# Re-ordering the two sweep boundaries: PSUM bank assignment of the second-sweep chunks and main tiles, and the waits and instruction order around them

A Trainium2 kernel in raw Bass, reviewed for correctness before it was run.

## The reference

~~~python
import numpy as np
import jax
import jax.numpy as jnp
def _softmax(x, axis=-1):
    return jax.nn.softmax(x, axis=axis)
def _gelu(x):
    return jax.nn.gelu(x, approximate=True)
def _silu(x):
    return jax.nn.silu(x)
def _sigmoid(x):
    return jax.nn.sigmoid(x)
def _layernorm(x, axis=-1, eps=1e-05):
    m = jnp.mean(x, axis=axis, keepdims=True)
    v = jnp.var(x, axis=axis, keepdims=True)
    return (x - m) / jnp.sqrt(v + eps)
def _scatter_add(tgt, idx, src, axis=0):
    return tgt.at[idx].add(src)
def _segment_sum(src, seg, n):
    return jax.ops.segment_sum(src, seg, n)
kernel_name = 'mk_adaln_ffn_d1_seqx_r4_1817b6'
def setup_inputs(seed: int=0):
    np.random.seed(seed)
    _w = jnp.asarray
    def _rec_inputs():
        import jax
        import jax.numpy as jnp
        _rk = jax.random.key(seed)
        x = -0.000125 + 0.9999 * jax.random.normal(jax.random.fold_in(_rk, 1), (8, 256, 1024), jnp.float32)
        _lenS = 256 - jax.random.randint(jax.random.fold_in(_rk, 7), (8,), 0, max(1, 256 // 4) + 1, jnp.int32)
        _lenS2 = 256 - jax.random.randint(jax.random.fold_in(_rk, 8), (8,), 0, max(1, 256 // 4) + 1, jnp.int32)
        itok_B_0_7 = jax.random.randint(jax.random.fold_in(_rk, 11), (8,), 0, 8, jnp.int32)
        return (x, itok_B_0_7)
    x, itok_B_0_7 = _rec_inputs()
    def _L0_cond_setup():
        import jax, jax.numpy as jnp
        import numpy as np
        TOP_K = 2
        LANG_BIAS = 5.0
        SCALING = 32.0 / 16.0
        LANGUAGE_PAD_ID = -1
        key = jax.random.key(seed)
        ks = jax.random.split(key, 6)
        B, T, D, O, E, R = (4, 512, 1024, 1024, 8, 16)
        x = jax.random.normal(ks[0], (B, T, D), dtype=jnp.float32)
        language_ids = jax.random.randint(ks[1], (B,), 0, E).astype(jnp.int64)
        W = jax.random.normal(ks[2], (O, D), dtype=jnp.float32) * (1.0 / np.sqrt(D))
        Wr = jax.random.normal(ks[3], (E, D), dtype=jnp.float32) * (1.0 / np.sqrt(D))
        A = jax.random.normal(ks[4], (E, R, D), dtype=jnp.float32) * (1.0 / np.sqrt(D))
        Bm = jax.random.normal(ks[5], (O, R), dtype=jnp.float32) * 0.0
        Bm = jnp.broadcast_to(Bm, (E, O, R)) + jax.random.normal(ks[5], (E, O, R), dtype=jnp.float32) * 0.02
        return {'x': x, 'language_ids': language_ids, 'W': W, 'Wr': Wr, 'A': A, 'B': Bm}
    _L0_cond_all = _L0_cond_setup()
    _L0_cond_in = {k: v for k, v in _L0_cond_all.items() if k in ('W', 'Wr', 'A', 'B')}
    del _L0_cond_all
    def _L0_ffn_setup():
        import jax, jax.numpy as jnp
        import numpy as np
        IN_F = 1024
        OUT_F = 1024
        N_CLUSTERS = 64
        THRESHOLD = 0.01
        TEMPERATURE = 0.1
        BATCH, SEQ = (4, 512)
        key = jax.random.key(seed)
        k1, k2, k3, k4, k5 = jax.random.split(key, 5)
        s = 1.0 / np.sqrt(IN_F)
        return {'input': jax.random.normal(k1, (BATCH, SEQ, IN_F), dtype=jnp.float32), 'weight': jax.random.normal(k2, (OUT_F, IN_F), dtype=jnp.float32) * s, 'bias': jax.random.uniform(k3, (OUT_F,), dtype=jnp.float32, minval=-s, maxval=s), 'centroids': jax.random.normal(k4, (N_CLUSTERS, IN_F), dtype=jnp.float32) * s, 'assignments': jax.random.randint(k5, (OUT_F,), 0, N_CLUSTERS, dtype=jnp.int32)}
    _L0_ffn_all = _L0_ffn_setup()
    _L0_ffn_in = {k: v for k, v in _L0_ffn_all.items() if k in ('weight', 'bias', 'centroids', 'assignments')}
    del _L0_ffn_all
    return {'x': x, 'itok_B_0_7': itok_B_0_7, 'L0_cond_W': _L0_cond_in['W'], 'L0_cond_Wr': _L0_cond_in['Wr'], 'L0_cond_A': _L0_cond_in['A'], 'L0_cond_B': _L0_cond_in['B'], 'L0_ffn_weight': _L0_ffn_in['weight'], 'L0_ffn_bias': _L0_ffn_in['bias'], 'L0_ffn_centroids': _L0_ffn_in['centroids'], 'L0_ffn_assignments': _L0_ffn_in['assignments']}
def reference(x, itok_B_0_7, L0_cond_W, L0_cond_Wr, L0_cond_A, L0_cond_B, L0_ffn_weight, L0_ffn_bias, L0_ffn_centroids, L0_ffn_assignments):
    import jax
    import jax.numpy as jnp
    def _L0_cond_ref(x, language_ids, W, Wr, A, B):
        import jax, jax.numpy as jnp
        import numpy as np
        TOP_K = 2
        LANG_BIAS = 5.0
        SCALING = 32.0 / 16.0
        LANGUAGE_PAD_ID = -1
        base = jnp.einsum('btd,od->bto', x, W)
        E = Wr.shape[0]
        logits = jnp.einsum('btd,ed->bte', x.astype(jnp.float32), Wr.astype(jnp.float32))
        expert_targets = language_ids
        valid = expert_targets >= 0
        tgt = jnp.where(valid, expert_targets, 0)
        bias = jax.nn.one_hot(tgt, E, dtype=logits.dtype) * LANG_BIAS
        bias = jnp.where(valid[:, None], bias, 0.0)
        logits = logits + bias[:, None, :]
        topw, topi = jax.lax.top_k(logits, TOP_K)
        weights = jax.nn.softmax(topw, axis=-1)
        gates = jnp.sum(jax.nn.one_hot(topi, E, dtype=weights.dtype) * weights[..., None], axis=-2)
        gates = gates.astype(x.dtype)
        h = jnp.einsum('btd,erd->bter', x, A)
        lora_out = jnp.einsum('bter,bte,eor->bto', h, gates, B)
        return base + SCALING * lora_out
    def _L0_ffn_ref(input, weight, bias, centroids, assignments):
        import jax, jax.numpy as jnp
        import numpy as np
        IN_F = 1024
        OUT_F = 1024
        N_CLUSTERS = 64
        THRESHOLD = 0.01
        TEMPERATURE = 0.1
        BATCH, SEQ = (4, 512)
        shape = input.shape
        x = input.reshape(-1, shape[-1])
        dots = jax.nn.softmax(x @ centroids.T / TEMPERATURE, axis=-1)
        hits = dots > THRESHOLD
        query_sel = jnp.any(hits, axis=1)
        cluster_sel = jnp.any(hits, axis=0)
        row_sel = cluster_sel[assignments]
        dense = x @ weight.T + bias
        out = jnp.where(query_sel[:, None] & row_sel[None, :], dense, jnp.zeros((), dense.dtype))
        return out.reshape(*shape[:-1], -1)
    x = x + _L0_ffn_ref(_L0_cond_ref(x, itok_B_0_7, L0_cond_W, L0_cond_Wr, L0_cond_A, L0_cond_B), L0_ffn_weight, L0_ffn_bias, L0_ffn_centroids, L0_ffn_assignments)
    return x
_drawn_inputs = setup_inputs
def setup_inputs(seed=0):
    import zlib
    import numpy as np
    out = dict(_drawn_inputs(seed))
    spreads = {}
    factors = {'L0_cond_Wr': 4.992, 'L0_ffn_bias': 4.394}
    for name, (base, spread) in spreads.items():
        noise = np.random.default_rng([zlib.crc32(name.encode()), seed]).standard_normal(out[name].shape)
        drawn = base * np.exp(spread * noise) if base else spread * noise
        out[name] = jnp.asarray(drawn.astype(out[name].dtype))
    for name, factor in factors.items():
        out[name] = (out[name] * factor).astype(out[name].dtype)
    return out
~~~

## The kernel before

This version passed the check below.

Parts that the change does not touch are left out, as marked.

~~~python
from contextlib import ExitStack
import concourse.bass as bass
from concourse import mybir
ALU = mybir.AluOpType
ACT = mybir.ActivationFunctionType
AX_X = mybir.AxisListType.X
F32 = mybir.dt.float32
F32R = mybir.dt.float32r
BF16 = mybir.dt.bfloat16
I32 = mybir.dt.int32
U32 = mybir.dt.uint32
P = 128
HALF = 512
LANG_BIAS = 5.0
SCALING = 2.0
THRESHOLD = 0.01
TEMPERATURE = 0.1
def adaln_ffn_kernel(nc, x, ids, W, Wr, A, B, V, bias, cent, assign, out):
    NB, S, D = x.shape
    O = W.shape[0]
    E, R, _ = A.shape
    C = cent.shape[0]
    FO = V.shape[0]
    ER = E * R
    T = NB * S
    NT = T // P
    NPAIR = NT // 2
    KD = D // P
    KO = O // P
    KG = KD + 1
    AW = ER + E
    AWG = AW + C
    F1 = HALF - C
    F2 = FO - F1
    CH = F2 // 2
    V1_TURNS, V2_TURNS = 4, KD - 2
    V1_ROWS, V2_ROWS = F1 // V1_TURNS, F2 // V2_TURNS
    TURN_V2 = V1_TURNS
    TURN_A = TURN_V2 + V2_TURNS
    TURN_PAIR = TURN_A + 1
    G_BASE = [(KG + 1) // 2, KG // 2]
    assert S == 2 * P and ER == P and KD == KO == NPAIR == 8 and FO == 2 * HALF and C < P and E <= 8
    x_t = x.rearrange("b s d -> (b s) d")
    out_t = out.rearrange("b s d -> (b s) d")
    W_t = W.rearrange("(p j) d -> p j d", j=KO)
    B_t = B.rearrange("e (p j) r -> p e (j r)", j=KO)
    xt_dram = nc.dram_tensor("xt_scratch", [NT * P, D], F32, kind="Internal").ap()
    def b_view(raw):
        return raw[:].rearrange("p (e a) b -> p e (a b)", e=E)
    def b_raw_view(raw):
        return raw[:].rearrange("p e (j r) -> p j e r", r=R)
    def b_split_view(split):
        return split[:].rearrange("p j (e r) -> p j e r", r=R)
    with ExitStack() as ctx:
        def sb(name, shape, dt, stack=ctx):
            return stack.enter_context(nc.sbuf_tensor(name, shape, dt))
        def sem(name):
            return ctx.enter_context(nc.semaphore(name))
# ... lines 59 to 122 left out
        ps_turn = ctx.enter_context(nc.psum_tensor("ps_turn", [P, 2, HALF], F32))
        ps_aw = ctx.enter_context(nc.psum_tensor("ps_aw", [P, 2, HALF], F32))
        ps_out = ctx.enter_context(nc.psum_tensor("ps_out", [P, 2, FO], F32))
# ... lines 126 to 156 left out
        hgt_lo_done = sem("hgt_lo_done")
        hgt_stored = sem("hgt_stored")
        logits_ready = sem("logits_ready")
        soft = sem("soft")
# ... lines 161 to 177 left out
        ROUTER_STEPS = 13
        SOFT_STEPS = 7
        block = ctx.enter_context(nc.Block())
        @block.sync
        def _(sp):
            def load_w(buf, visit, d):
                if not (isinstance(visit, int) and visit == 0):
                    sp.wait_ge(w_hi_done[buf], visit)
                    sp.wait_ge(w_lo_done[buf], visit)
                if d is None:
                    sp.dma_start(b_view(wraw[buf]), B_t).then_inc(w_landed[buf], 16)
                else:
                    sp.dma_start(wraw[buf][:], W_t[:, :, bass.ts(d, P)]).then_inc(w_landed[buf], 16)
            def load_x(buf, tile):
                sp.dma_start(xraw[buf][:], x_t[bass.ts(tile, P), :]).then_inc(x_landed[buf], 16)
            sp.dma_start(cent_raw[:], cent).then_inc(cent_landed, 16)
            for v in range(V1_TURNS):
                sp.dma_start(vraw[v][0:V1_ROWS, :], V[v * V1_ROWS:(v + 1) * V1_ROWS, :]).then_inc(v_landed[v], 16)
            load_w(0, 0, None)
            load_w(1, 0, 0)
            with sp.Fori(0, V2_TURNS // 2) as i:
                for s in range(2):
                    sp.wait_ge(turned[1], 2 * i + s + 3)
                    sp.dma_start(vraw[s][0:V2_ROWS, :],
                                 V[bass.ds(V2_ROWS * (2 * i + s) + F1, V2_ROWS), :]).then_inc(v_landed[s], 16)
                    load_w(s, i + 1, 2 * i + s + 1)
            sp.dma_start(a_raw[:], A.rearrange("e r d -> (e r) d")).then_inc(small_landed, 16)
            sp.dma_start(wr_raw[:], Wr).then_inc(small_landed, 16)
            sp.dma_start(ids_raw[:], ids.partition_broadcast(P)).then_inc(assign_landed, 16)
            sp.dma_start(as_raw[:], assign.partition_broadcast(C)).then_inc(assign_landed, 16)
            load_w(0, KD // 2, KD - 1)
            load_w(1, KD // 2, None)
            sp.wait_ge(turned[1], TURN_A)
            load_x(0, 0)
            load_x(1, 1)
            def second_sweep(n, buf, visit, last=False):
                load_w(buf, visit, n)
                for c in range(2):
                    sp.wait_ge(turned[1], TURN_PAIR + 2 * n + c + 1)
                    load_x(c, c if last else 2 * n + 2 + c)
                    sp.wait_ge(xt_kept[c], 2 * n + 2)
                    sp.dma_start(xt_dram[bass.ts(2 * n + c, P), :],
                                 xt_raw[c][:].rearrange("p k t -> p (k t)")).then_inc(xt_stored[c], 16)
            second_sweep(0, 0, 5)
            with sp.Fori(0, NPAIR // 2 - 1) as i:
                second_sweep(2 * i + 1, 1, i + 5)
                second_sweep(2 * i + 2, 0, i + 6)
            second_sweep(NPAIR - 1, 1, 8, last=True)
            sp.wait_ge(g_ready[0], G_BASE[0])
            sp.wait_ge(g_ready[1], G_BASE[1])
            sp.dma_start(bias_row[:], bias.partition_broadcast(P)).then_inc(bias_landed, 16)
            def load_xt(b, tile):
                sp.dma_start(xt_raw[b][:].rearrange("p k t -> p (k t)"),
# ... lines 231 to 255 left out
            for c in range(2):
                cols = slice(c * HALF, (c + 1) * HALF)
                sp.wait_ge(result_done[1], NPAIR + c)
                sp.dma_start(out_t[(NT - 1) * P:NT * P, cols], xraw[1][:, cols]).then_inc(out_stored[1], 16)
            sp.wait_ge(out_stored[0], 16 * NPAIR)
            sp.wait_ge(out_stored[1], 16 * (NPAIR + 1))
# ... lines 262 to 273 left out
        def _(act):
            def copy(dst, src):
                return nc.scalar.activation(dst, src, ACT.Copy)
            def turn_to(dst_of_half, number, width=P, ps=ps_turn):
                for h in range(2):
                    act.wait_ge(turned[h], number + 1)
                    copy(dst_of_half(h), ps[:, h, 0:4 * width].rearrange("p (k t) -> p k t", t=width)
                         ).then_inc(turn_hi[h], 1)
            def turn_tile(b, number):
                for h in range(2):
                    act.wait_ge(turned[h], number + 1)
                    ps = ps_turn[:, h, :].rearrange("p (k t) -> p k t", t=P)
                    copy(xt_raw[b][:, 4 * h:4 * h + 4, :], ps).then_inc(xt_kept[b], 1)
                    copy(xt_hi[b][:, 4 * h:4 * h + 4, :], ps).then_inc(turn_hi[h], 1)
            def split_w(buf, visit, is_b=False):
                act.wait_ge(w_landed[buf], 16 * (visit + 1))
                if is_b:
                    copy(b_split_view(w_hi[buf]), b_raw_view(wraw[buf])).then_inc(w_hi_done[buf], 1)
                else:
                    copy(w_hi[buf][:], wraw[buf][:]).then_inc(w_hi_done[buf], 1)
            act.wait_ge(small_turned, 1)
            copy(vt1_hi[:, :, F1:HALF], ps_aw[:, 1, :].rearrange("p (k c) -> p k c", c=C)).then_inc(small_hi, 1)
            for v in range(V1_TURNS):
                turn_to(lambda h: vt1_hi[:, 4 * h:4 * h + 4, v * V1_ROWS:(v + 1) * V1_ROWS], v, V1_ROWS,
                        ps_turn_v[v % 2])
                if v == 1:
                    split_w(0, 0, is_b=True)
            def g_block(m, bank, visit):
                act.wait_ge(g_ready[bank], visit + 1)
                copy(g_hi[:, bass.ds(m, 1), 0:F1].rearrange("p a f -> p (a f)"), ps_g[bank][:, 0:F1])
                dst = gb_hi[:] if isinstance(m, int) and m == 0 else \
                    aw_hi[:, bass.ds(m - 1, 1), AW:AWG].rearrange("p a c -> p (a c)")
                copy(dst, ps_g[bank][:, F1:HALF]).then_inc(g_hi_done[bank], 1)
            split_w(1, 0)
            g_block(0, 0, 0)
            with act.Fori(0, V2_TURNS // 2) as i:
                for s in range(2):
                    act.wait_ge(g_ready[s], i + 1)
                    split_w(s, i + 1)
                    turn_to(lambda h: vt2_hi[:, 4 * h:4 * h + 4, bass.ts(2 * i + s, V2_ROWS)],
                            TURN_V2 + 2 * i + s, V2_ROWS)
                    g_block(2 * i + s + 1, 1 - s, i + s)
            act.wait_ge(g_ready[0], KD // 2)
            split_w(0, KD // 2)
            turn_to(lambda h: aw_hi[:, 4 * h:4 * h + 4, 0:ER], TURN_A)
            act.wait_ge(small_turned, 2)
            copy(aw_hi[:, :, ER:AW], ps_aw[:, 0, 0:KD * E].rearrange("p (k e) -> p k e", e=E)).then_inc(small_hi, 1)
            g_block(KD - 1, 1, KD // 2 - 1)
            act.wait_ge(g_ready[1], KD // 2)
            split_w(1, KD // 2, is_b=True)
            g_block(KD, 0, KD // 2)
            def g_chunk(c, m):
                act.wait_ge(g_ready[c], G_BASE[c] + m + 1)
                copy(g_hi[:, bass.ds(m, 1), F1 + c * CH:F1 + (c + 1) * CH].rearrange("p a f -> p (a f)"),
                     ps_g[c][:, 0:CH]).then_inc(g_hi_done[c], 1)
            def router_exp(n):
                act.wait_ge(router, ROUTER_STEPS * n + 7)
                nc.scalar.activation(e2[:], diff[:], ACT.Exp).then_inc(e2_ready, 1)
            def split_hgt(n):
                act.wait_ge(hgt_ready, n + 1)
                copy(hgt_hi[:], ps_hgt).then_inc(hgt_hi_done, 1)
            def softmax_exp(n):
                act.wait_ge(soft, SOFT_STEPS * n + 2)
                for c in range(2):
                    nc.scalar.activation(ex[:, c, :], ps_aw[:, c, AW:AWG], ACT.Exp, bias=negb[:, c:c + 1],
                                         scale=1.0 / TEMPERATURE, accum_out=esum[:, c:c + 1]).then_inc(exp_done, 1)
            def second_sweep(n, buf, visit):
                first = isinstance(n, int) and n == 0
                if not first:
                    router_exp(n - 1)
                    act.wait_ge(aw_ready[0], n)
                    act.wait_ge(xt_stored[0], 16 * n)
                turn_tile(0, TURN_PAIR + 2 * n)
                if not first:
                    split_hgt(n - 1)
                    softmax_exp(n - 1)
                    act.wait_ge(aw_ready[1], n)
                    act.wait_ge(xt_stored[1], 16 * n)
                turn_tile(1, TURN_PAIR + 2 * n + 1)
                if first:
                    act.wait_ge(g_ready[0], G_BASE[0])
                else:
                    act.wait_ge(g_ready[1], G_BASE[1] + n)
                split_w(buf, visit)
                for c in range(2):
                    g_chunk(c, n)
            second_sweep(0, 0, 5)
            with act.Fori(0, NPAIR // 2 - 1) as i:
                second_sweep(2 * i + 1, 1, i + 5)
                second_sweep(2 * i + 2, 0, i + 6)
            second_sweep(NPAIR - 1, 1, 8)
            router_exp(NPAIR - 1)
            def split_tile(b, visit, tile):
                act.wait_ge(xt_landed[b], 16 * visit + 16)
                copy(xt_hi[b][:], xt_raw[b][:]).then_inc(xt_hi_done[b], 1)
                copy(hx_hi[b][:], hgt_all[:, bass.ts(tile, P)]).then_inc(hx_hi_done, 1)
            split_hgt(NPAIR - 1)
            softmax_exp(NPAIR - 1)
            act.wait_ge(hgt_stored, NPAIR)
            for b in range(2):
                act.wait_ge(aw_ready[b], NPAIR)
                split_tile(b, 0, b)
            for c in range(2):
                g_chunk(c, KD)
            act.wait_ge(mask_ready, 1)
            copy(mask_row[:].rearrange("p (c f) -> p c f", c=2), ps_aw[:]).then_inc(mask_done, 1)
            with act.Fori(1, NPAIR) as i:
                for b in range(2):
                    act.wait_ge(main_ready[b], i)
                    split_tile(b, i, 2 * i + b)
        @block.vector
        def _(dve):
            def rest(dst, src, hi):
                return nc.vector.tensor_tensor(dst, src, hi.bitcast(F32), ALU.subtract)
            def turn_to(hi_of_half, lo_of_half, number, width=P, ps=ps_turn):
                for h in range(2):
                    dve.wait_ge(turn_hi[h], number + 1)
                    rest(lo_of_half(h), ps[:, h, 0:4 * width].rearrange("p (k t) -> p k t", t=width),
                         hi_of_half(h)).then_inc(turn_lo[h], 1)
            def split_w(buf, visit, is_b=False):
                dve.wait_ge(w_hi_done[buf], visit + 1)
                if is_b:
                    rest(b_split_view(w_lo[buf]), b_raw_view(wraw[buf]),
                         b_split_view(w_hi[buf])).then_inc(w_lo_done[buf], 1)
                else:
                    rest(w_lo[buf][:], wraw[buf][:], w_hi[buf][:]).then_inc(w_lo_done[buf], 1)
            def turn_x(b, number):
                for h in range(2):
                    dve.wait_ge(turn_hi[h], number + 1)
                rest(xt_lo[b][:], xt_raw[b][:], xt_hi[b][:]).then_inc(xt_split[b], 1)
            dve.wait_ge(small_hi, 1)
            rest(vt1_lo[:, :, F1:HALF], ps_aw[:, 1, :].rearrange("p (k c) -> p k c", c=C),
                 vt1_hi[:, :, F1:HALF]).then_inc(small_lo, 1)
            for v in range(V1_TURNS):
                turn_to(lambda h: vt1_hi[:, 4 * h:4 * h + 4, v * V1_ROWS:(v + 1) * V1_ROWS],
                        lambda h: vt1_lo[:, 4 * h:4 * h + 4, v * V1_ROWS:(v + 1) * V1_ROWS], v, V1_ROWS,
                        ps_turn_v[v % 2])
                if v == 1:
                    split_w(0, 0, is_b=True)
            def g_block(m, bank, visit):
                dve.wait_ge(g_hi_done[bank], visit + 1)
                at = (slice(None), bass.ds(m, 1), slice(0, F1))
                rest(g_lo[at].rearrange("p a f -> p (a f)"), ps_g[bank][:, 0:F1],
                     g_hi[at].rearrange("p a f -> p (a f)"))
                if isinstance(m, int) and m == 0:
                    lo, hi = gb_lo[:], gb_hi[:]
                else:
                    at = (slice(None), bass.ds(m - 1, 1), slice(AW, AWG))
                    lo, hi = (t[at].rearrange("p a c -> p (a c)") for t in (aw_lo, aw_hi))
                rest(lo, ps_g[bank][:, F1:HALF], hi).then_inc(g_lo_done[bank], 1)
            split_w(1, 0)
            g_block(0, 0, 0)
            with dve.Fori(0, V2_TURNS // 2) as i:
                for s in range(2):
                    split_w(s, i + 1)
                    turn_to(lambda h: vt2_hi[:, 4 * h:4 * h + 4, bass.ts(2 * i + s, V2_ROWS)],
                            lambda h: vt2_lo[:, 4 * h:4 * h + 4, bass.ts(2 * i + s, V2_ROWS)],
                            TURN_V2 + 2 * i + s, V2_ROWS)
                    g_block(2 * i + s + 1, 1 - s, i + s)
            split_w(0, KD // 2)
            turn_to(lambda h: aw_hi[:, 4 * h:4 * h + 4, 0:ER], lambda h: aw_lo[:, 4 * h:4 * h + 4, 0:ER], TURN_A)
            dve.wait_ge(small_hi, 2)
            rest(aw_lo[:, :, ER:AW], ps_aw[:, 0, 0:KD * E].rearrange("p (k e) -> p k e", e=E),
                 aw_hi[:, :, ER:AW]).then_inc(small_lo, 1)
            g_block(KD - 1, 1, KD // 2 - 1)
            split_w(1, KD // 2, is_b=True)
            dve.wait_ge(const_ready, 5)
            dve.wait_ge(assign_landed, 32)
            nc.vector.memset(hit_sum[:], 0.0).then_inc(setup_step, 1)
            nc.vector.tensor_tensor(lang_bias[:], ids_raw[:].unsqueeze(2).broadcast_to([P, NB, E]),
                                    iota8[:].unsqueeze(1).broadcast_to([P, NB, E]),
                                    ALU.is_equal).then_inc(setup_step, 1)
            nc.vector.tensor_scalar(as_neg[:], as_raw[:], 0.0, float(C), ALU.is_lt, ALU.mult).then_inc(setup_step, 1)
            dve.wait_ge(setup_step, 3)
            nc.vector.tensor_scalar(lang_bias[:], lang_bias[:], LANG_BIAS, None, ALU.mult).then_inc(setup_step, 1)
            nc.vector.tensor_tensor(as_neg[:], as_raw[:], as_neg[:], ALU.add).then_inc(setup_step, 1)
            dve.wait_ge(setup_step, 5)
            nc.vector.tensor_scalar(as_neg[:], as_neg[:], 0.0, float(C - 1), ALU.max, ALU.min).then_inc(setup_step, 1)
            dve.wait_ge(setup_step, 6)
            nc.vector.tensor_scalar(onehot_a[:], as_neg[:], pidx[0:C, :], None, ALU.is_equal).then_inc(setup_step, 1)
            dve.wait_ge(setup_step, 7)
            g_block(KD, 0, KD // 2)
            def g_chunk(c, m):
                dve.wait_ge(g_hi_done[c], G_BASE[c] + m + 1)
                at = (slice(None), bass.ds(m, 1), slice(F1 + c * CH, F1 + (c + 1) * CH))
                rest(g_lo[at].rearrange("p a f -> p (a f)"), ps_g[c][:, 0:CH],
                     g_hi[at].rearrange("p a f -> p (a f)")).then_inc(g_lo_done[c], 1)
            def route(n):
                base = ROUTER_STEPS * n
                dve.wait_ge(aw_ready[1], n + 1)
                def biased(c):
                    nc.vector.tensor_tensor(rl[:, c, :], ps_aw[:, c, ER:AW],
                                            lang_bias[:, bass.ds(n, 1), :].rearrange("p a e -> p (a e)"),
                                            ALU.add).then_inc(router, 1)
                def gap(c):
                    nc.vector.tensor_tensor(diff[:, c:c + 1], m8[:, c, 1:2], m8[:, c, 0:1],
# ... lines 470 to 498 left out
                nc.vector.tensor_tensor(hg[:].rearrange("p c (e r) -> p c e r", r=R),
                                        ps_aw[:, :, 0:ER].rearrange("p c (e r) -> p c e r", r=R),
                                        gates[:].unsqueeze(3).broadcast_to([P, 2, E, R]),
                                        ALU.mult).then_inc(hg_ready, 1)
            def split_hgt(n):
                dve.wait_ge(hgt_hi_done, n + 1)
                rest(hgt_lo[:], ps_hgt, hgt_hi[:]).then_inc(hgt_lo_done, 1)
                nc.vector.tensor_copy(hgt_all[:, bass.ts(n, 2 * P)], ps_hgt).then_inc(hgt_stored, 1)
            def softmax_max(n):
                dve.wait_ge(logits_ready, n + 1)
                nc.vector.tensor_reduce(mx[:], ps_aw[:, :, AW:AWG], AX_X, ALU.max).then_inc(soft, 1)
                dve.wait_ge(soft, SOFT_STEPS * n + 1)
                nc.vector.tensor_scalar(negb[:], mx[:], -1.0 / TEMPERATURE, None, ALU.mult).then_inc(soft, 1)
            def softmax_hits(n):
                dve.wait_ge(exp_done, 2 * n + 2)
# ... lines 514 to 516 left out
                    nc.vector.tensor_scalar(hits[:, c, :], ex[:, c, :], rsum[:, c:c + 1], THRESHOLD,
                                            ALU.mult, ALU.is_gt).then_inc(soft, 1)
                dve.wait_ge(soft, SOFT_STEPS * n + 5)
                nc.vector.tensor_reduce(qsel[:, bass.ts(n, 2)], hits[:], AX_X, ALU.max).then_inc(soft, 1)
                nc.vector.tensor_tensor(hit_sum[:], hit_sum[:], hits[:], ALU.add).then_inc(soft, 1)
            def second_sweep(n, buf, visit):
                first = isinstance(n, int) and n == 0
                if not first:
                    route(n - 1)
                turn_x(0, TURN_PAIR + 2 * n)
                if not first:
                    split_hgt(n - 1)
                    softmax_max(n - 1)
                turn_x(1, TURN_PAIR + 2 * n + 1)
                if not first:
                    softmax_hits(n - 1)
                split_w(buf, visit)
                for c in range(2):
                    g_chunk(c, n)
            second_sweep(0, 0, 5)
            with dve.Fori(0, NPAIR // 2 - 1) as i:
                second_sweep(2 * i + 1, 1, i + 5)
                second_sweep(2 * i + 2, 0, i + 6)
            second_sweep(NPAIR - 1, 1, 8)
            route(NPAIR - 1)
            split_hgt(NPAIR - 1)
            softmax_max(NPAIR - 1)
            def split_tile(b, visit, tile):
                dve.wait_ge(xt_hi_done[b], visit + 1)
                rest(xt_lo[b][:], xt_raw[b][:], xt_hi[b][:]).then_inc(xt_split[b], 1)
                dve.wait_ge(hx_hi_done, tile + 1)
                rest(hx_lo[b][:], hgt_all[:, bass.ts(tile, P)], hx_hi[b][:]).then_inc(hx_lo_done, 1)
            softmax_hits(NPAIR - 1)
            dve.wait_ge(soft, SOFT_STEPS * NPAIR)
            nc.vector.tensor_copy(hit_b[:], hit_sum[:]).then_inc(hit_ready, 1)
            dve.wait_ge(hgt_stored, NPAIR)
            split_tile(0, 0, 0)
            g_chunk(0, KD)
            split_tile(1, 0, 1)
            g_chunk(1, KD)
            dve.wait_ge(count_ready, 1)
            nc.vector.tensor_scalar(csel[:], ps_aw[0:C, 0, 0:P], 0.0, None, ALU.is_gt).then_inc(csel_ready, 1)
            def finish(b, i, cols=slice(0, FO), part=0):
                dve.wait_ge(main_ready[b], i + 1 + part)
                nc.vector.tensor_tensor(dense[:, cols], ps_out[:, b, cols], bias_row[:, cols],
                                        ALU.add).then_inc(added[b], 1)
                dve.wait_ge(added[b], i + 1 + part)
                nc.vector.scalar_tensor_tensor(out=dense[:, cols], in0=dense[:, cols],
                                               scalar=qsel[:, bass.ds(2 * i + b, 1)], in1=mask_row[:, cols],
                                               op0=ALU.mult, op1=ALU.mult).then_inc(masked, 1)
                dve.wait_ge(masked, 2 * i + b + 1 + part)
                dve.wait_ge(x_landed[b], 16 * (NPAIR + 1 + i))
                nc.vector.tensor_tensor(xraw[b][:, cols], dense[:, cols], xraw[b][:, cols],
                                        ALU.add).then_inc(result_done[b], 1)
            dve.wait_ge(mask_done, 1)
            dve.wait_ge(bias_landed, 16)
            finish(0, 0)
            with dve.Fori(1, NPAIR) as i:
                split_tile(0, i, 2 * i)
                dve.wait_ge(result_done[0], i)
                finish(1, i - 1)
                split_tile(1, i, 2 * i + 1)
                dve.wait_ge(result_done[1], i)
                finish(0, i)
            dve.wait_ge(result_done[0], NPAIR)
            for c in range(2):
                finish(1, NPAIR - 1, slice(c * HALF, (c + 1) * HALF), c)
        @block.tensor
        def _(pe):
            def turn(src_of_k, number, rows=P, ps=ps_turn, free=None):
                sems, count = free or (turn_lo, number)
                for h in range(2):
                    if not (isinstance(count, int) and count <= 0):
                        pe.wait_ge(sems[h], count)
                    for k in range(4):
                        last = nc.tensor.transpose(ps[:, h, k * rows:(k + 1) * rows], src_of_k(4 * h + k),
                                                   ident[0:rows, 0:rows])
                    last.then_inc(turned[h], 1)
            def turn_v(buf, rows, number, **where):
                turn(lambda j: vraw[buf][0:rows, j::KO], number, rows, **where)
            def turn_tile(b, visit, number):
                pe.wait_ge(x_landed[b], 16 * (visit + 1))
                free = (turn_lo, TURN_PAIR) if isinstance(number, int) and number == TURN_PAIR else (turn_hi, number)
                turn(lambda k: xraw[b][:, k * P:(k + 1) * P], number, free=free)
            def product(dst, left, right, j0=0, j1=KO):
                for j in range(j0, j1):
                    l_hi, l_lo = left(j)
                    r_hi, r_lo = right(j)
                    nc.tensor.matmul(dst, l_hi, r_hi, start=(j == 0), stop=False)
                    nc.tensor.matmul(dst, l_hi, r_lo, start=False, stop=False)
                    last = nc.tensor.matmul(dst, l_lo, r_hi, start=False, stop=(j == KO - 1))
                return last
            pe.wait_ge(const_ready, 2)
            pe.wait_ge(cent_landed, 16)
            for j in range(KO):
                last = nc.tensor.transpose(ps_aw[:, 1, j * C:(j + 1) * C], cent_raw[:, j::KO], ident[0:C, 0:C])
            last.then_inc(small_turned, 1)
            for v in range(V1_TURNS):
                pe.wait_ge(v_landed[v], 16)
                turn_v(v, V1_ROWS, v, ps=ps_turn_v[v % 2], free=(turn_lo, v - 1))
            def g_part(buf, bank, j0, j1):
                return product(ps_g[bank], lambda j: (w_hi[buf][:, j, :], w_lo[buf][:, j, :]),
                               lambda j: (vt1_hi[:, j, :], vt1_lo[:, j, :]), j0, j1)
            def first_sweep_step(buf, visit, turn_between=None):
                pe.wait_ge(w_lo_done[buf], visit + 1)
                if not (isinstance(visit, int) and visit == 0):
                    pe.wait_ge(g_lo_done[buf], visit)
                g_part(buf, buf, 0, 4)
                if turn_between is not None:
                    turn_between()
                g_part(buf, buf, 4, KO).then_inc(g_ready[buf], 1)
            def turn_a():
                pe.wait_ge(small_landed, 32)
                turn(lambda k: a_raw[:, k * P:(k + 1) * P], TURN_A)
                for k in range(KD):
                    last = nc.tensor.transpose(ps_aw[:, 0, k * E:(k + 1) * E], wr_raw[:, k * P:(k + 1) * P],
                                               ident[0:E, 0:E])
                last.then_inc(small_turned, 1)
            pe.wait_ge(small_lo, 1)
            for h in range(2):
# ... lines 637 to 643 left out
            v2_turn(0, 0)
            g_part(1, 1, 4, KO).then_inc(g_ready[1], 1)
            first_sweep_step(0, 1, lambda: v2_turn(0, 1))
            with pe.Fori(1, V2_TURNS // 2) as i:
                first_sweep_step(1, i, lambda: v2_turn(i, 0))
                first_sweep_step(0, i + 1, lambda: v2_turn(i, 1))
            first_sweep_step(1, KD // 2 - 1, turn_a)
            first_sweep_step(0, KD // 2)
            def g_chunk(buf, c, j0, j1):
                return product(ps_g[c][:, 0:CH], lambda j: (w_hi[buf][:, j, :], w_lo[buf][:, j, :]),
                               lambda j: (vt2_hi[:, j, c * CH:(c + 1) * CH], vt2_lo[:, j, c * CH:(c + 1) * CH]),
                               j0, j1)
            def token_product(c, n):
                pe.wait_ge(xt_split[c], n + 1)
                last = product(ps_aw[:, c, 0:AWG], lambda k: (xt_hi[c][:, k, :], xt_lo[c][:, k, :]),
                               lambda k: (aw_hi[:, k, :], aw_lo[:, k, :]))
                last.then_inc(aw_ready[c], 1)
            def turn_hg(n):
                pe.wait_ge(hg_ready, n + 1)
                if not (isinstance(n, int) and n == 0):
                    pe.wait_ge(hgt_stored, n)
                for c in range(2):
                    last = nc.tensor.transpose(ps_hgt[:, c * P:(c + 1) * P], hg[:, c, :], ident[:])
                last.then_inc(hgt_ready, 1)
            def lora_logits(n):
                pe.wait_ge(hgt_lo_done, n + 1)
                for c in range(2):
                    for hl, gb in ((hgt_hi, gb_hi), (hgt_hi, gb_lo), (hgt_lo, gb_hi)):
                        last = nc.tensor.matmul(ps_aw[:, c, AW:AWG], hl[:, c * P:(c + 1) * P], gb[:],
                                                start=False, stop=True, skip_group_check=True)
                last.then_inc(logits_ready, 1)
            def second_sweep(n, buf, visit, prev=None, tokens=True):
                if tokens:
                    turn_tile(0, n, TURN_PAIR + 2 * n)
                pe.wait_ge(w_lo_done[buf], visit + 1)
                pe.wait_ge(g_lo_done[0], G_BASE[0] + n)
                g_chunk(buf, 0, 0, 6 if tokens else 7)
                if prev is not None:
                    turn_hg(prev)
                last = g_chunk(buf, 0, 6 if tokens else 7, KO)
                last.then_inc(g_ready[0], 1)
                pe.wait_ge(g_lo_done[1], G_BASE[1] + n)
                g_chunk(buf, 1, 0, 1)
                if prev is not None:
                    lora_logits(prev)
                if tokens:
                    turn_tile(1, n, TURN_PAIR + 2 * n + 1)
                g_chunk(buf, 1, 1, 4)
                if tokens:
                    if prev is not None:
                        pe.wait_ge(exp_done, 2 * n)
                    token_product(0, n)
                g_chunk(buf, 1, 4, KO).then_inc(g_ready[1], 1)
                if tokens:
                    token_product(1, n)
            pe.wait_ge(small_lo, 2)
            for h in range(2):
                pe.wait_ge(turn_lo[h], TURN_PAIR)
                pe.wait_ge(g_lo_done[h], G_BASE[h])
            second_sweep(0, 1, 4)
            second_sweep(1, 0, 5, 0)
            second_sweep(2, 1, 5, 1)
            with pe.Fori(1, NPAIR // 2 - 1) as i:
                second_sweep(2 * i + 1, 0, i + 5, 2 * i)
                second_sweep(2 * i + 2, 1, i + 5, 2 * i + 1)
            second_sweep(NPAIR - 1, 0, 8, NPAIR - 2)
            second_sweep(KD, 1, 8, NPAIR - 1, tokens=False)
            pe.wait_ge(hit_ready, 1)
            for c in range(2):
                last = nc.tensor.matmul(ps_aw[0:C, 0, 0:P], hit_b[:, c, :], ones_b[:], start=(c == 0), stop=(c == 1))
            last.then_inc(count_ready, 1)
            def column_mask():
                pe.wait_ge(csel_ready, 1)
                for c in range(2):
                    last = nc.tensor.matmul(ps_aw[:, c, :], csel[:], onehot_a[:, c * HALF:(c + 1) * HALF],
                                            start=True, stop=True)
                last.then_inc(mask_ready, 1)
            def main_tile(b, i, first=False, last_tile=False):
                pe.wait_ge(xt_split[b], NPAIR + 1 + i)
                if not first:
                    pe.wait_ge(added[b], i)
                for chunks in ((0,), (1,)) if last_tile else ((0, 1),):
                    for k in range(KG):
                        l_hi = xt_hi[b][:, k, :] if k < KD else hx_hi[b][:]
                        l_lo = xt_lo[b][:, k, :] if k < KD else hx_lo[b][:]
                        r = k + 1 if k < KD else 0
                        if k == KD:
                            pe.wait_ge(hx_lo_done, 2 * i + b + 1)
                        for left, g in ((l_hi, g_hi), (l_hi, g_lo), (l_lo, g_hi)):
                            for c in chunks:
                                last = nc.tensor.matmul(ps_out[:, b, c * HALF:(c + 1) * HALF], left,
                                                        g[:, r, c * HALF:(c + 1) * HALF],
                                                        start=k == 0 and g is g_hi and left is l_hi,
                                                        stop=k == KD and left is l_lo)
                        if k == 1 and first and b == 0:
                            column_mask()
                    last.then_inc(main_ready[b], 1)
            for c in range(2):
                pe.wait_ge(g_lo_done[c], G_BASE[c] + KG)
            pe.wait_ge(hgt_stored, NPAIR)
            main_tile(0, 0, first=True)
            main_tile(1, 0, first=True)
            with pe.Fori(1, NPAIR - 1) as i:
                for b in range(2):
                    main_tile(b, i)
            main_tile(0, NPAIR - 1)
            main_tile(1, NPAIR - 1, last_tile=True)
_INS = ["x", "itok_B_0_7", "L0_cond_W", "L0_cond_Wr", "L0_cond_A", "L0_cond_B",
        "L0_ffn_weight", "L0_ffn_bias", "L0_ffn_centroids", "L0_ffn_assignments"]
def kernel(**inputs):
# ... lines 754 to 758 left out
    for name in _INS:
        a = np.ascontiguousarray(inputs[name])
        arrays[f"in_{name}"] = a
        args.append(nc.dram_tensor(f"in_{name}", a.shape, mybir.dt.from_np(a.dtype), kind="ExternalInput").ap())
    shape = inputs["x"].shape
    out = nc.dram_tensor("out_0", shape, F32, kind="ExternalOutput").ap()
    adaln_ffn_kernel(nc, *args, out)
    r = run_bass_kernel_spmd(nc, [arrays], core_ids=[0])
    return r.results[0]["out_0"]
~~~

## The change

The change shortens the stalls at the start and end of the second sweep. Second-sweep chunk 0 takes the bank that the first sweep frees first (`BANK = [1, 0]`), so the tensor engine need not wait for the last first-sweep block before it turns the first token tile. At the end, the first main tile goes into the other half of `ps_out`, so it can start while the last G row is still being evacuated, and tile 0 is split earlier on the scalar and vector engines. One B load is moved ahead of two V loads, and `split_hgt` moves ahead of `turn_x` on the vector engine.

~~~diff
--- before.py
+++ after.py
@@ -38,8 +38,9 @@
     TURN_V2 = V1_TURNS
     TURN_A = TURN_V2 + V2_TURNS
     TURN_PAIR = TURN_A + 1
     G_BASE = [(KG + 1) // 2, KG // 2]
+    BANK = [1, 0]
     assert S == 2 * P and ER == P and KD == KO == NPAIR == 8 and FO == 2 * HALF and C < P and E <= 8
     x_t = x.rearrange("b s d -> (b s) d")
     out_t = out.rearrange("b s d -> (b s) d")
     W_t = W.rearrange("(p j) d -> p j d", j=KO)
@@ -192,9 +193,10 @@
                 sp.dma_start(xraw[buf][:], x_t[bass.ts(tile, P), :]).then_inc(x_landed[buf], 16)
             sp.dma_start(cent_raw[:], cent).then_inc(cent_landed, 16)
             for v in range(V1_TURNS):
                 sp.dma_start(vraw[v][0:V1_ROWS, :], V[v * V1_ROWS:(v + 1) * V1_ROWS, :]).then_inc(v_landed[v], 16)
-            load_w(0, 0, None)
+                if v == 1:
+                    load_w(0, 0, None)
             load_w(1, 0, 0)
             with sp.Fori(0, V2_TURNS // 2) as i:
                 for s in range(2):
                     sp.wait_ge(turned[1], 2 * i + s + 3)
@@ -322,11 +324,12 @@
             act.wait_ge(g_ready[1], KD // 2)
             split_w(1, KD // 2, is_b=True)
             g_block(KD, 0, KD // 2)
             def g_chunk(c, m):
-                act.wait_ge(g_ready[c], G_BASE[c] + m + 1)
+                bank = BANK[c]
+                act.wait_ge(g_ready[bank], G_BASE[bank] + m + 1)
                 copy(g_hi[:, bass.ds(m, 1), F1 + c * CH:F1 + (c + 1) * CH].rearrange("p a f -> p (a f)"),
-                     ps_g[c][:, 0:CH]).then_inc(g_hi_done[c], 1)
+                     ps_g[bank][:, 0:CH]).then_inc(g_hi_done[bank], 1)
             def router_exp(n):
                 act.wait_ge(router, ROUTER_STEPS * n + 7)
                 nc.scalar.activation(e2[:], diff[:], ACT.Exp).then_inc(e2_ready, 1)
             def split_hgt(n):
@@ -342,8 +345,10 @@
                 if not first:
                     router_exp(n - 1)
                     act.wait_ge(aw_ready[0], n)
                     act.wait_ge(xt_stored[0], 16 * n)
+                else:
+                    act.wait_ge(setup_step, 7)
                 turn_tile(0, TURN_PAIR + 2 * n)
                 if not first:
                     split_hgt(n - 1)
                     softmax_exp(n - 1)
@@ -352,9 +357,9 @@
                 turn_tile(1, TURN_PAIR + 2 * n + 1)
                 if first:
                     act.wait_ge(g_ready[0], G_BASE[0])
                 else:
-                    act.wait_ge(g_ready[1], G_BASE[1] + n)
+                    act.wait_ge(g_ready[BANK[1]], G_BASE[BANK[1]] + n)
                 split_w(buf, visit)
                 for c in range(2):
                     g_chunk(c, n)
             second_sweep(0, 0, 5)
@@ -366,16 +371,18 @@
             def split_tile(b, visit, tile):
                 act.wait_ge(xt_landed[b], 16 * visit + 16)
                 copy(xt_hi[b][:], xt_raw[b][:]).then_inc(xt_hi_done[b], 1)
                 copy(hx_hi[b][:], hgt_all[:, bass.ts(tile, P)]).then_inc(hx_hi_done, 1)
+            act.wait_ge(aw_ready[0], NPAIR)
+            act.wait_ge(hgt_stored, NPAIR - 1)
+            split_tile(0, 0, 0)
             split_hgt(NPAIR - 1)
             softmax_exp(NPAIR - 1)
+            g_chunk(0, KD)
+            act.wait_ge(aw_ready[1], NPAIR)
+            g_chunk(1, KD)
+            split_tile(1, 0, 1)
             act.wait_ge(hgt_stored, NPAIR)
-            for b in range(2):
-                act.wait_ge(aw_ready[b], NPAIR)
-                split_tile(b, 0, b)
-            for c in range(2):
-                g_chunk(c, KD)
             act.wait_ge(mask_ready, 1)
             copy(mask_row[:].rearrange("p (c f) -> p c f", c=2), ps_aw[:]).then_inc(mask_done, 1)
             with act.Fori(1, NPAIR) as i:
                 for b in range(2):
@@ -453,12 +460,13 @@
             nc.vector.tensor_scalar(onehot_a[:], as_neg[:], pidx[0:C, :], None, ALU.is_equal).then_inc(setup_step, 1)
             dve.wait_ge(setup_step, 7)
             g_block(KD, 0, KD // 2)
             def g_chunk(c, m):
-                dve.wait_ge(g_hi_done[c], G_BASE[c] + m + 1)
+                bank = BANK[c]
+                dve.wait_ge(g_hi_done[bank], G_BASE[bank] + m + 1)
                 at = (slice(None), bass.ds(m, 1), slice(F1 + c * CH, F1 + (c + 1) * CH))
-                rest(g_lo[at].rearrange("p a f -> p (a f)"), ps_g[c][:, 0:CH],
-                     g_hi[at].rearrange("p a f -> p (a f)")).then_inc(g_lo_done[c], 1)
+                rest(g_lo[at].rearrange("p a f -> p (a f)"), ps_g[bank][:, 0:CH],
+                     g_hi[at].rearrange("p a f -> p (a f)")).then_inc(g_lo_done[bank], 1)
             def route(n):
                 base = ROUTER_STEPS * n
                 dve.wait_ge(aw_ready[1], n + 1)
                 def biased(c):
@@ -522,11 +530,11 @@
             def second_sweep(n, buf, visit):
                 first = isinstance(n, int) and n == 0
                 if not first:
                     route(n - 1)
+                    split_hgt(n - 1)
                 turn_x(0, TURN_PAIR + 2 * n)
                 if not first:
-                    split_hgt(n - 1)
                     softmax_max(n - 1)
                 turn_x(1, TURN_PAIR + 2 * n + 1)
                 if not first:
                     softmax_hits(n - 1)
@@ -538,28 +546,29 @@
                 second_sweep(2 * i + 1, 1, i + 5)
                 second_sweep(2 * i + 2, 0, i + 6)
             second_sweep(NPAIR - 1, 1, 8)
             route(NPAIR - 1)
-            split_hgt(NPAIR - 1)
-            softmax_max(NPAIR - 1)
             def split_tile(b, visit, tile):
                 dve.wait_ge(xt_hi_done[b], visit + 1)
                 rest(xt_lo[b][:], xt_raw[b][:], xt_hi[b][:]).then_inc(xt_split[b], 1)
                 dve.wait_ge(hx_hi_done, tile + 1)
                 rest(hx_lo[b][:], hgt_all[:, bass.ts(tile, P)], hx_hi[b][:]).then_inc(hx_lo_done, 1)
+            dve.wait_ge(hgt_stored, NPAIR - 1)
+            split_tile(0, 0, 0)
+            split_hgt(NPAIR - 1)
+            softmax_max(NPAIR - 1)
+            g_chunk(0, KD)
             softmax_hits(NPAIR - 1)
             dve.wait_ge(soft, SOFT_STEPS * NPAIR)
             nc.vector.tensor_copy(hit_b[:], hit_sum[:]).then_inc(hit_ready, 1)
-            dve.wait_ge(hgt_stored, NPAIR)
-            split_tile(0, 0, 0)
-            g_chunk(0, KD)
-            split_tile(1, 0, 1)
             g_chunk(1, KD)
             dve.wait_ge(count_ready, 1)
             nc.vector.tensor_scalar(csel[:], ps_aw[0:C, 0, 0:P], 0.0, None, ALU.is_gt).then_inc(csel_ready, 1)
+            split_tile(1, 0, 1)
+            dve.wait_ge(hgt_stored, NPAIR)
             def finish(b, i, cols=slice(0, FO), part=0):
                 dve.wait_ge(main_ready[b], i + 1 + part)
-                nc.vector.tensor_tensor(dense[:, cols], ps_out[:, b, cols], bias_row[:, cols],
+                nc.vector.tensor_tensor(dense[:, cols], ps_out[:, 1 - b, cols], bias_row[:, cols],
                                         ALU.add).then_inc(added[b], 1)
                 dve.wait_ge(added[b], i + 1 + part)
                 nc.vector.scalar_tensor_tensor(out=dense[:, cols], in0=dense[:, cols],
                                                scalar=qsel[:, bass.ds(2 * i + b, 1)], in1=mask_row[:, cols],
@@ -649,9 +658,9 @@
                 first_sweep_step(0, i + 1, lambda: v2_turn(i, 1))
             first_sweep_step(1, KD // 2 - 1, turn_a)
             first_sweep_step(0, KD // 2)
             def g_chunk(buf, c, j0, j1):
-                return product(ps_g[c][:, 0:CH], lambda j: (w_hi[buf][:, j, :], w_lo[buf][:, j, :]),
+                return product(ps_g[BANK[c]][:, 0:CH], lambda j: (w_hi[buf][:, j, :], w_lo[buf][:, j, :]),
                                lambda j: (vt2_hi[:, j, c * CH:(c + 1) * CH], vt2_lo[:, j, c * CH:(c + 1) * CH]),
                                j0, j1)
             def token_product(c, n):
                 pe.wait_ge(xt_split[c], n + 1)
@@ -675,15 +684,15 @@
             def second_sweep(n, buf, visit, prev=None, tokens=True):
                 if tokens:
                     turn_tile(0, n, TURN_PAIR + 2 * n)
                 pe.wait_ge(w_lo_done[buf], visit + 1)
-                pe.wait_ge(g_lo_done[0], G_BASE[0] + n)
+                pe.wait_ge(g_lo_done[BANK[0]], G_BASE[BANK[0]] + n)
                 g_chunk(buf, 0, 0, 6 if tokens else 7)
                 if prev is not None:
                     turn_hg(prev)
                 last = g_chunk(buf, 0, 6 if tokens else 7, KO)
-                last.then_inc(g_ready[0], 1)
-                pe.wait_ge(g_lo_done[1], G_BASE[1] + n)
+                last.then_inc(g_ready[BANK[0]], 1)
+                pe.wait_ge(g_lo_done[BANK[1]], G_BASE[BANK[1]] + n)
                 g_chunk(buf, 1, 0, 1)
                 if prev is not None:
                     lora_logits(prev)
                 if tokens:
@@ -692,15 +701,14 @@
                 if tokens:
                     if prev is not None:
                         pe.wait_ge(exp_done, 2 * n)
                     token_product(0, n)
-                g_chunk(buf, 1, 4, KO).then_inc(g_ready[1], 1)
+                g_chunk(buf, 1, 4, KO).then_inc(g_ready[BANK[1]], 1)
                 if tokens:
                     token_product(1, n)
             pe.wait_ge(small_lo, 2)
             for h in range(2):
                 pe.wait_ge(turn_lo[h], TURN_PAIR)
-                pe.wait_ge(g_lo_done[h], G_BASE[h])
             second_sweep(0, 1, 4)
             second_sweep(1, 0, 5, 0)
             second_sweep(2, 1, 5, 1)
             with pe.Fori(1, NPAIR // 2 - 1) as i:
@@ -728,19 +736,20 @@
                         l_lo = xt_lo[b][:, k, :] if k < KD else hx_lo[b][:]
                         r = k + 1 if k < KD else 0
                         if k == KD:
                             pe.wait_ge(hx_lo_done, 2 * i + b + 1)
+                        if k == KD - 1 and first and b == 0:
+                            for c in range(2):
+                                pe.wait_ge(g_lo_done[c], G_BASE[c] + KG)
                         for left, g in ((l_hi, g_hi), (l_hi, g_lo), (l_lo, g_hi)):
                             for c in chunks:
-                                last = nc.tensor.matmul(ps_out[:, b, c * HALF:(c + 1) * HALF], left,
+                                last = nc.tensor.matmul(ps_out[:, 1 - b, c * HALF:(c + 1) * HALF], left,
                                                         g[:, r, c * HALF:(c + 1) * HALF],
                                                         start=k == 0 and g is g_hi and left is l_hi,
                                                         stop=k == KD and left is l_lo)
                         if k == 1 and first and b == 0:
                             column_mask()
                     last.then_inc(main_ready[b], 1)
-            for c in range(2):
-                pe.wait_ge(g_lo_done[c], G_BASE[c] + KG)
             pe.wait_ge(hgt_stored, NPAIR)
             main_tile(0, 0, first=True)
             main_tile(1, 0, first=True)
             with pe.Fori(1, NPAIR - 1) as i:
~~~

## The check

The check is the build for the chip, then a run in the instruction-level simulator with its race detector on. The run must end, and the outputs must be finite and agree with the reference within bounds. The ways it can end:

A. it passes
B. a data race: two accesses to the same memory (SBUF, PSUM or DRAM) that nothing orders, a PSUM bank conflict among them
C. a semaphore race: a wait that different increments can meet, or an increment or clear that is not ordered with a wait and can change what the wait sees
D. deadlock or hang: instructions wait on each other for ever, whether the build finds the cycle, the simulator stops, or the run times out
E. NaN or inf turns up in an output or on the way
F. wrong values: finite, but they differ from the reference by more than the check allows
G. a read of memory that was never written or still holds another tile's data, or an access out of bounds
H. the build refuses the kernel: no space, an operand or instruction that the hardware rules do not allow, or a check of the builder such as low-precision accumulation
I. the chip stops the program with an error

## The review, before the run

**Bank swap, counts.** The first sweep uses bank 0 for m = 0, 2, 4, 6, 8 (five visits) and bank 1 for m = 1, 3, 5, 7 (four), so `G_BASE` = [5, 4].
- Chunk 0 now uses bank 1. PE waits `g_lo_done[1]` ≥ 4+n, ACT waits `g_ready[1]` ≥ 5+m, and DVE waits `g_hi_done[1]` ≥ 5+m.
- Chunk 1 uses bank 0, with 5+n, 6+m and 6+m.
- Every producer and consumer goes through `BANK`, including both `then_inc` calls in PE's `second_sweep`. The totals of 13 and 14 match `G_BASE[c] + KG`.

**Reuse of `w_hi`.** For n ≥ 1, ACT's `split_w` must follow PE's last read of that buffer, which is the end of chunk 1. The wait is now `g_ready[BANK[1]]` ≥ 5+n, which is that event. The n = 0 case still waits for `g_ready[0]` ≥ 5, the end of `first_sweep_step(0, KD // 2)`.

**Removed `g_lo_done[h]` wait before `second_sweep(0)`.**
- Chunk 0 waits for bank 1 itself.
- `aw_lo[:, 7, AW:AWG]` comes from the last block in bank 0. `token_product(0, 0)` reads it after `g_lo_done[0]` ≥ 5, so it is ordered.
- `vt2` is covered by `turn_lo` ≥ `TURN_PAIR`.
- The old wait also ordered DVE's setup before ACT's first writes of `xt_raw` and `xt_hi`. `act.wait_ge(setup_step, 7)` replaces that, and setup makes exactly seven increments. The later `g_block(KD, ...)` on DVE touches only G, `aw` and `ps_g`.

**Moved `split_hgt` on DVE.** It needs ACT's `hgt_hi_done`. That needs PE's `turn_hg`, which needs `route`, already issued by DVE. ACT's preceding `turn_tile(0)` needs only PE's turn, issued first in the sweep. There is no cycle. `hgt_hi` and `hgt_lo` are rewritten only after a later PE transpose, which follows the earlier `lora_logits` in PE order.

**Tail, tile 0 split early.** ACT waits `aw_ready[0]` ≥ 8, so PE has finished with `xt_hi[0]` and `xt_lo[0]`. `hgt_stored` ≥ 7 covers the tile 0 and 1 columns, written at n = 0. `router_exp(7)` comes before it and implies `aw_ready[1]` ≥ 8, so PE has left sweep 7. Both engines wait for `hgt_stored` ≥ 8 before their loops.

**Tail, deadlock.**
- DVE's `g_chunk(0, KD)` needs ACT after `softmax_exp(7)`, which needs `soft` ≥ 51, already given by `softmax_max(7)`.
- `hit_ready` comes before `count_ready`, and `csel` comes before `split_tile(1, 0, 1)`.
- PE's `column_mask` at k = 1 needs only `csel_ready`. The chain closes.

**Delayed G wait.** `main_tile(0, 0)` reads rows 1 to 7 for k = 0 to 6. Those rows are covered by the waits of 12 and 13 in `second_sweep(KD)`. Row 8 is read at k = 7, just after the new waits. Row 0 comes last.

**Least trusted place: `ps_out[:, 1 - b, ...]`.** PE may start writing `ps_out[:, 1]` while DVE still reads `ps_g` in `g_chunk(1, KD)`. That is safe only if the `ps_g` bank it reads, bank 0, lies outside `ps_out[:, 1]`, and the definition is not shown. The Trainium skill's PSUM page calls a same-bank access by two engines a collision, so another layout would be a race. The swap makes sense only with that layout. `ps_hgt` is covered by `hgt_stored` ≥ 8 in either half. `main_tile(1, 0)` enters `ps_out[:, 0]` after the G waits. `finish` reads `1 - b` too, and `added[b]` still guards reuse.

**Accumulation.** `turn_hg` now falls inside a bank 1 group. `ps_hgt` (256 columns) cannot share that bank with the 288-column chunk, so its transposes do not clear that group's bits.

**Second doubt.** `hx_hi` and `hx_lo` are now written before `split_hgt(7)`. An alias with `hgt_hi` would break this, but nothing shown suggests one.

**Moved B load.** It has its own buffer and semaphore, and its consumer comes after turn 1. Safe. Operations, shapes, dtypes and matmul order within each group are unchanged.

Chances: A 82, B 8, C 1, D 3, E 1, F 3, G 1, H 1, I 0.

Forecast: A

## The result

The version passed the check.

## An earlier try

An earlier version of this change failed with a data race:

~~~text
RaceCondition: Single-core race (core 0)
WRITE(xt0_hi) without proper synchronization with prior op READ(as_raw) which is DVE instruction #55, but this WRITE is only synchronized with DVE instructions through #47.
Prior Instruction I-926 : DVE TensorTensor out=[dt.float32@as_neg_set:[[1024, 64], [1, 1024]]] in=[dt.int32@as_raw_set:[[1024, 64], [1, 1024]], dt.float32@as_neg_set:[[1024, 64], [1, 1024]]] op=AluOpType.add  update:S[setup_step]++1
Current Instruction I-520 : ACT Activation out=[dt.float32r@xt0_hi_set:[[1024, 128], [1, 512]]] in=[dt.float32@ps_turn_set:[[1024, 128], [1, 512]], 0, 1, 0] func=ActivationFunctionType.Copy  update:S[turn_hi0]++1
~~~

From that version to this one:

~~~diff
--- before.py
+++ after.py
@@ -340,18 +340,20 @@
                 for c in range(2):
                     nc.scalar.activation(ex[:, c, :], ps_aw[:, c, AW:AWG], ACT.Exp, bias=negb[:, c:c + 1],
                                          scale=1.0 / TEMPERATURE, accum_out=esum[:, c:c + 1]).then_inc(exp_done, 1)
             def second_sweep(n, buf, visit):
                 first = isinstance(n, int) and n == 0
                 if not first:
                     router_exp(n - 1)
                     act.wait_ge(aw_ready[0], n)
                     act.wait_ge(xt_stored[0], 16 * n)
+                else:
+                    act.wait_ge(setup_step, 7)
                 turn_tile(0, TURN_PAIR + 2 * n)
                 if not first:
                     split_hgt(n - 1)
                     softmax_exp(n - 1)
                     act.wait_ge(aw_ready[1], n)
                     act.wait_ge(xt_stored[1], 16 * n)
                 turn_tile(1, TURN_PAIR + 2 * n + 1)
                 if first:
                     act.wait_ge(g_ready[0], G_BASE[0])
~~~

## Which parts matter

Each of these was run through the same check:

- the change without its part at lines 346 to 377 (from `turn_tile(0, TURN_PAIR + 2 * n)`) of the kernel before: failed with a data race ("RaceCondition: Single-core race (core 0) / WRITE(xt0_hi) without proper synchronization with prior op READ(as_raw) which is DVE instruction #55, but this WRITE is only synchronized with DVE instructions through #47. / Prior Instruction I-927 : DVE TensorTensor out=[dt.float32@as_neg_set:[[1024, 64], [1, 1024]]] in=[dt.int32@as_raw_set:[[1024, 64], [1, 1024]], dt.float32@as_neg_set:[[1024, 64], [1, 1024]]] op=AluOpType.add  update:S[setup_step]++1")
- the change without its part at lines 653 to 685 (from `return product(ps_g[c][:, 0:CH], lambda j: (w_hi[buf][:, j, :], w_lo[b`) of the kernel before: deadlocked ("DeadlockException: Deadlock detected! / simulate(): machine quiescent with 44 timeline(s) still parked — deadlock: /   core 0 I-1882: parked on DeviceAcquire { device: Engine { engine: PE, component: WAIT_STAGE }, role: OTHER, parts: DeviceParts { mask: 65535, mode: 0 } }")
- the change without its part at lines 696 to 742 (from `g_chunk(buf, 1, 4, KO).then_inc(g_ready[1], 1)`) of the kernel before: deadlocked ("DeadlockException: Deadlock detected! / simulate(): machine quiescent with 41 timeline(s) still parked — deadlock: /   core 0 I-1903: parked on DeviceAcquire { device: Engine { engine: PE, component: WAIT_STAGE }, role: OTHER, parts: DeviceParts { mask: 65535, mode: 0 } }")

## Why

**Setup against the first token tile.** This place decided an earlier try. PE used to wait `pe.wait_ge(g_lo_done[h], G_BASE[h])` before the second sweep.

For h = 0 that is a count of 5, whose fifth increment comes from DVE's `g_block(KD, 0, KD // 2)`, after the seven setup instructions. ACT got its order through PE's transposes and `turned`.

The waits on DVE that remain just before the first tile turn, `small_lo` ≥ 2 and `turn_lo[h]` ≥ `TURN_PAIR`, are both met earlier in DVE's code than setup. Even `g_lo_done[1]` ≥ 4 is met before it. Nothing then orders ACT's write of `xt_hi[0]` after DVE's reads of `as_raw`. The race report means that the two share storage.

`act.wait_ge(setup_step, 7)` restores the edge. Setup increments `setup_step` 3 + 2 + 1 + 1 = 7 times, so 7 is reached only when all of it is done. The earlier try lacked only this wait and raced. Leaving out lines 346 to 377, which takes the wait away, gave the same report on the same pair. The other edits in that part were not separately tested.

**Bank counts.** The first sweep leaves `G_BASE` = [5, 4]. Chunk 0 now counts on bank 1 and chunk 1 on bank 0, in PE, ACT and DVE alike. The two deadlocked runs fit a half-done swap:

- Without lines 653 to 685, both chunks increment `g_ready[0]`. ACT's `g_chunk(0, 0)` waits for `g_ready[1]` ≥ 5, which never comes. DVE waits behind ACT for `g_hi_done[1]` ≥ 5. PE goes on to sweep 1 and parks at `g_lo_done[0]` ≥ 6, an increment that DVE would give only later in its code.
- Without lines 696 to 742, both chunks increment `g_ready[1]`. ACT gets past `g_chunk(0, 0)` and stops at `g_chunk(1, 0)`, waiting for `g_ready[0]` ≥ 6. DVE stops behind it, before `route(0)`. PE, in sweep 1, stops in `turn_hg` at `hg_ready` ≥ 1.

The tool text names PE's wait stage but no semaphore, so these traces come from the code.

**Last G row.** `main_tile(0, 0)` reads rows 1 to 7 at k = 0 to 6. PE waited for counts of 12 on bank 1 and 13 on bank 0 in `second_sweep(KD, ...)`, which cover row 7. Row 8 is read at k = 7, after the moved wait for 14 and 13. In DVE's code both `g_chunk(c, KD)` calls also come before `csel`, so the wait for `csel_ready` in `column_mask` at k = 1 follows them too; a version without the moved wait was not run.

**The other half of `ps_out`.** `ps_turn`, `ps_aw` and `ps_out` take 2 + 2 + 4 = 8 banks, all of PSUM, so `ps_g` must overlay one or more of them. `main_tile(0, 0)` writes `ps_out[:, 1]` before the moved wait, while `g_chunk(1, KD)` on ACT and DVE may still read bank 0 of `ps_g`. The clean run agrees with that bank lying in half 0. The definition is left out, and no run isolates this edit.

**Tail order.** DVE's `csel` precedes `split_tile(1, 0, 1)`, and PE's `column_mask` at k = 1 needs only `csel_ready`. With the moved G wait at k = 7, no engine waits for something behind its own wait. Placing `csel` after a step that needs `main_tile(0, 0)` to end would close a cycle; not run.

The early B load and the moved `split_hgt` were not tested apart. Whether the change saves time is not shown either.

## On a chip

The Trainium skill's PSUM page says that two engines on one bank and quadrant at once raise an error and spoil data, even at different columns, so a chip run in which the two overlap in time would test whether the early main tile stays clear of the `ps_g` banks. That layout is in lines left out, and nothing shown was run on a chip or timed.

## The review in hindsight

The forecast was right. The step that decided it was the look at what the removed PE wait had ordered besides G: "The old wait also ordered DVE's setup before ACT's first writes of `xt_raw` and `xt_hi`." The review then matched `act.wait_ge(setup_step, 7)` to seven increments. The earlier try shows that the kernel races without this edge.

The bank counts in the review (5+n, 6+m and 4+n, 5+m) are the ones that the two deadlocked runs break.

One argument could have gone further. The review left the home of `ps_g` open at "the definition is not shown". The visible `ps_turn`, `ps_aw` and `ps_out` already fill all eight banks. `ps_turn` and `ps_aw` are written in every step of the second sweep that handles tokens, so an overlay in `ps_out` was the likely layout, and which of its banks remained open.

## What to carry to other kernels

When a wait is removed or moved later, list everything it ordered through other engines, including buffers that share storage under other names, and find the new edge for each. Check where the remaining waits are met in the producer's code order: a wait met before the hazardous read orders nothing after it. When a bank is renamed, change every wait and increment on every engine together, then recount from the base, since, by the traces above, one chunk's increment on the wrong bank is enough to stall PE, ACT and DVE.
